# A change to a kernel

A Trainium2 kernel in raw Bass. Each change is traced through the code before it is run; then its result is given, and at the end why.

## The inputs

The reference program's inputs, by name, type and shape:

~~~text
x: float32 [32, 112, 256]
ctx_768: float32 [32, 375, 192]
L0_xattn_Wq: float32 [256, 512]
L0_xattn_Wk: float32 [192, 512]
L0_xattn_Wv: float32 [192, 512]
L0_xattn_Wout: float32 [512, 256]
L0_xattn_bout: float32 [256]
L0_ffn_Wr: float32 [256, 8]
L0_ffn_rb: float32 [8]
L0_ffn_W1: float32 [8, 256, 512]
L0_ffn_W2: float32 [8, 512, 256]
L0_ffn_W3: float32 [8, 256, 512]
L0_ffn_Ws1: float32 [256, 512]
L0_ffn_Ws2: float32 [512, 256]
L0_ffn_Ws3: float32 [256, 512]
~~~

## The kernel

This version passes the check below. Parts that the changes do not touch are left out, as marked.

~~~python
from contextlib import ExitStack
import concourse.bass as bass
from concourse import mybir
F32 = mybir.dt.float32
F32R = mybir.dt.float32r
U32 = mybir.dt.uint32
ALU = mybir.AluOpType
ACT = mybir.ActivationFunctionType
AX = mybir.AxisListType
EPS = 1e-5
def wait(eng, sem, count):
    if not isinstance(count, int) or count > 0:
        eng.wait_ge(sem, count)
# ... lines 14 to 27 left out
        before = among(PROLOGUE)
    else:
        before = among(PROLOGUE) - ("w" in kinds) + among(names_of(1, False)) * p
# ... lines 31 to 51 left out
    before = names_of(p, last)
# ... lines 53 to 60 left out
        before = names_of(*where)
    u = before[at]
    return (False, split_count(*where, u)) if u[0] in "vg" else (True, done_count(*where, u))
def build(nc, x, ctx, Wq, Wk, Wv, Wout, bout, Wr, rb, W1, W2, W3, Ws1, Ws2, Ws3, out):
    B, N, D = x.shape
    _, M, C = ctx.shape
    INNER = Wq.shape[1]
    HEADS, DH = 8, INNER // 8
    E, _, H = W1.shape
    TOKENS = B * N
# ... lines 71 to 80 left out
    CHUNK = 512
    CHUNKS = TOKENS // CHUNK
    TC = CHUNK // 128
# ... lines 84 to 86 left out
    assert CHUNKS == 7 and TILES == 28 and MH == 4
# ... lines 88 to 96 left out
    sem = lambda name: top.enter_context(nc.semaphore(name))
    with top:
# ... lines 99 to 122 left out
        def load_expert(eng, w1, w3, w2, s):
            eng.dma_start(stage[:, 0:1024].rearrange("p (k n) -> p k n", k=2),
                          w1.rearrange("(k p) n -> p k n", p=128)).then_inc(s, 16)
            eng.dma_start(stage[:, 1024:2048].rearrange("p (k n) -> p k n", k=2),
                          w3.rearrange("(k p) n -> p k n", p=128)).then_inc(s, 16)
            eng.dma_start(stage[:, 2048:3072].rearrange("p (k n) -> p k n", k=4),
# ... lines 129 to 131 left out
def attention(nc, g):
# ... lines 133 to 139 left out
    (wr, rb_sb, wr_split, first_logits, router_in, W1, W2, W3, Wr, rb, PIECES, TC, CHUNK, E) = (
        g[k] for k in "wr rb_sb wr_split first_logits router_in W1 W2 W3 Wr rb PIECES TC CHUNK E".split())
# ... lines 142 to 147 left out
    sem = lambda name: own.enter_context(nc.semaphore(name))
    with own:
# ... lines 150 to 217 left out
        def split_lo(eng, n):
            kind, i = AW[n]
            eng.wait_ge(aw_hi, n + 1)
            rows = slice(0, 64) if kind in "kv" and i == 1 else slice(0, 128)
            lo, hi, w = piece(W_LO[kind], kind, i)[rows], piece(W_HI[kind], kind, i)[rows].bitcast(F32), staged(n, kind)[rows]
            if kind == "q":
                eng.scalar_tensor_tensor(lo, w, QSCALE, hi, ALU.mult, ALU.subtract).then_inc(aw_lo[kind], 1)
            else:
                eng.tensor_tensor(lo, w, hi, ALU.subtract).then_inc(aw_lo[kind], 1)
# ... lines 227 to 239 left out
        def rounds(eng, body):
            body(0)
            with eng.Fori(1, PAIRS - 1) as p:
# ... lines 243 to 251 left out
        def _(sp):
            def load_ctx(b, i):
                rows = ctx_rows(b)
                sp.dma_start(ctx_in[i][0:KR, :, 0:192], rows).then_inc(ctx_loaded[i], 16)
                sp.dma_start(ctx_in[i][0:KR, :, 192:256], rows[:, :, 128:192]).then_inc(ctx_loaded[i], 16)
# ... lines 257 to 289 left out
            def load_half(h):
                for n, rows in enumerate((w1_rows, w3_rows)):
                    sp.dma_start(stage[:, 1536 + n * 512:2048 + n * 512],
                                 rows[bass.ds(h, 1), :, :].rearrange("o p n -> p (o n)")).then_inc(half_in, 16)
# ... lines 294 to 347 left out
        def _(pool):
# ... lines 349 to 473 left out
        def _(act):
# ... lines 475 to 694 left out
        def _(dve):
# ... lines 696 to 991 left out
        def _(pe):
# ... lines 993 to 1111 left out
            def scores(p, last, s):
# ... lines 1113 to 1119 left out
                for n, (q, k) in enumerate(((q_hi, k_hi), (q_lo, k_hi), (q_hi, k_lo))):
                    for half in range(2):
                        rows = slice(64 * half, 64 * half + 64)
                        mm = pe.matmul(S_BANKS[0:N, half, 0:ME], q[rows, m, i, :], k[i][rows, m, :],
# ... lines 1124 to 1185 left out
                sums(p, 3)
                run(p, False, "k30")
                run(p, False, "v00")
                run(p, False, "q0")
                scores(p, False, 7)
                sums(p, 4)
                turn_probs(p, 5)
                run(p, False, "w0")
                run(p, False, "v10")
                sums(p, 5)
                run(p, False, "c01")
                run(p, False, "c11")
                turn_probs(p, 6)
            rounds(pe, body)
            p = PAIRS - 1
            scores(p, True, 0)
            run(p, True, "q1")
            run(p, True, "v20")
            run(p, True, "k31")
            turn_probs(p - 1, 7)
            scores(p, True, 1)
            sums(p - 1, 6)
            run(p, True, "k01")
            run(p, True, "k11")
            scores(p, True, 2)
            turn_probs(p, 0)
            sums(p - 1, 7)
            run(p, True, "v21")
            run(p, True, "v11")
            scores(p, True, 3)
            turn_probs(p, 1)
            sums(p, 0)
            run(p, True, "v01")
            turn_probs(p, 2)
            scores(p, True, 4)
            run(p, True, "k21")
            run(p, True, "t0")
            scores(p, True, 5)
            sums(p, 1)
            turn_probs(p, 3)
            run(p, True, "t1")
            run(p, True, "w1")
            sums(p, 2)
            turn_probs(p, 4)
            scores(p, True, 6)
            run(p, True, "g0")
            sums(p, 3)
            run(p, True, "g1")
            turn_probs(p, 5)
            scores(p, True, 7)
            sums(p, 4)
            run(p, True, "u1")
            turn_probs(p, 6)
            run(p, True, "u0")
            sums(p, 5)
            run(p, True, "h1")
            turn_probs(p, 7)
            run(p, True, "h0")
            run(p, True, "r")
            sums(p, 6)
            run(p, True, "y0")
            run(p, True, "y1")
            sums(p, 7)
            run(p, True, "w0")
            run(p, True, "z1")
def experts(nc, g):
    (outf, x1_dram, wsplit, xs_dram, HALVES, ROW, CAP, TOKENS) = (
        g[k] for k in "outf x1_dram wsplit xs_dram HALVES ROW CAP TOKENS".split())
    PAIRS, wr_split, first_logits, rb_sb, x1_stored, first_x, first_rows, z_first, DONE_TILES, x1_second = (
        g[k] for k in "PAIRS wr_split first_logits rb_sb x1_stored xn2 first_rows z_first DONE_TILES x1_second".split())
    (stats, mean_var, var_eps, rstd, minus_half, firstT_hi, firstT_lo) = (
        g[k] for k in "stats2 mean_var2 var_eps2 rstd2 minus_half2 firstT_hi firstT_lo".split())
    (D, E, H, TILES, CHUNK, CHUNKS, TC, MH, PIECES, RSCALE) = (
        g[k] for k in "D E H TILES CHUNK CHUNKS TC MH PIECES RSCALE".split())
    (stage, w_hi1, w_lo1, ident, bank) = (g[k] for k in "stage w_hi1 w_lo1 ident bank".split())
    BLOCK = 128
    BLOCKS = (2 * TOKENS - 1) // BLOCK + E
    SHARED_FIRST = TILES - DONE_TILES
    STEPS = [("S", t) for t in range(DONE_TILES, TILES)] + [("R", j) for j in range(BLOCKS)]
    LAST = len(STEPS)
# ... lines 1266 to 1271 stand in the diff
    sem = lambda name: own.enter_context(nc.semaphore(name))
    with own:
        ring = sb("ring", [128, 2 * SLOT + TILES * D], F32R)
        acc = ring[:, 2 * SLOT:2 * SLOT + TILES * D].bitcast(F32).rearrange("p (t d) -> p t d", d=D)
        moreT_hi = [sb(f"moreT_hi{i}", [128, 2, CHUNK], F32R) for i in range(2)]
        moreT_lo = [sb(f"moreT_lo{i}", [128, 2, CHUNK], F32R) for i in range(2)]
        XT_BUF = [0, 1, 0, 2, 1, 0, 2]
        xT_hi = [([firstT_hi] + moreT_hi)[b] for b in XT_BUF]
        xT_lo = [([firstT_lo] + moreT_lo)[b] for b in XT_BUF]
        hT_hi = [sb(f"hT_hi{i}", [128, MH, BLOCK], F32R) for i in range(2)]
        hT_lo = [sb(f"hT_lo{i}", [128, MH, BLOCK], F32R) for i in range(2)]
        xr_hi = [sb(f"xr_hi{i}", [128, 2, BLOCK], F32R) for i in range(2)]
        xr_lo = [sb(f"xr_lo{i}", [128, 2, BLOCK], F32R) for i in range(2)]
        xg = [sb(f"xg{i}", [128, ROW]) for i in range(4)]
        rows_a = sb("rows_a", [128, TC * 2 * ROW])
        rows = [t.rearrange("p (t i r) -> p t i r", t=TC, i=2)
                for t in (rows_a[:], stage[:, 0:TC * 2 * ROW], first_rows[:])]
        FREE = TC * 2 * ROW
        sil = [stage[:, FREE + i * H:FREE + (i + 1) * H] for i in range(2)]
        hid = [sb(f"hid{i}", [128, H]) for i in range(2)]
        y_sb = [stage[:, FREE + 2 * H + i * D:FREE + 2 * H + (i + 1) * D] for i in range(3)]
        y_sb.append(sb("y_sb3", [128, D])[:])
        nbias = sb("nbias", [128, TC])
        part = sb("part", [128, TC, E])
        logits = sb("logits", [128, TILES, E])
        biased = sb("biased", [128, TC, E])
        top = sb("top", [128, TC, 8])
        top_at = sb("top_at", [128, TC, 8], U32)
        top_atf = sb("top_atf", [128, TC, 2])
        pick = sb("pick", [128, 2, TILES, E])
        both = sb("both", [128, TILES, E], F32R)
        both_sum = sb("both_sum", [128, E])
        seen = sb("seen", [128, CHUNKS + 1, E], F32R)
        at = sb("at", [128, TC, E])
        picked = sb("picked", [128, 2, TC, E])
        slot_f = sb("slot_f", [128, 2, TC])
        slot_u = sb("slot_u", [128, 2, TILES], U32)
        chosen, chosen_e = sb("chosen", [128, 2, TC]), sb("chosen_e", [128, 2, TC])
        most, total, total_inv = sb("most", [128, TC]), sb("total", [128, TC]), sb("total_inv", [128, TC])
        euler = sb("euler", [128, 2, TC])
        dump, earlier = sb("dump", [128, BLOCKS + 1]), sb("earlier", [128, BLOCKS + 1])
        must_f, must_land = sb("must_f", [128, BLOCKS]), sb("must_land", [128, BLOCKS], U32)
        iota_e, base_e, ones_e = sb("iota_e", [128, E]), sb("base_e", [128, E]), sb("ones_e", [128, E])
        iota_p, iota_j = sb("iota_p", [128, 1]), sb("iota_j", [128, BLOCKS])
        upper, ones = sb("upper", [128, 128], F32R), sb("ones", [128, 128], F32R)
        upper_f = sb("upper_f", [128, 128])
        count, blocks_f = sb("count", [128, E]), sb("blocks_f", [128, E])
        blocks_up = sb("blocks_up", [128, E + 1])
        table_rows = sb("table_rows", [128, 3, E])
        past = sb("past", [128, BLOCKS, E])
        past_of = sb("past_of", [128, 3, BLOCKS, E])
        expert1, of_block = sb("expert1", [128, BLOCKS]), sb("of_block", [128, 3, BLOCKS])
        within, first_row = sb("within", [128, BLOCKS]), sb("first_row", [128, BLOCKS])
        row_f, left = sb("row_f", [128, BLOCKS]), sb("left", [128, BLOCKS])
        from_row = sb("from_row", [128, BLOCKS], U32)
        outside = sb("outside", [128, BLOCKS], U32)
        ring_at, ring_need = sb("ring_at", [128, BLOCKS], U32), sb("ring_need", [128, BLOCKS], U32)
        ring_free = sb("ring_free", [128, E + 1], U32)
        last_row, row_end = sb("last_row", [128, 1]), sb("row_end", [128, E], U32)
        zero_row = sb("zero_row", [128, ROW])
        to_row, share = sb("to_row", [128, BLOCKS], U32), sb("share", [128, BLOCKS])
        A3, A1, HT, YB, XB = bank[0:2], bank[2:4], bank[4], bank[5], bank[6:8]
        x1_loaded = [sem(f"x1_loaded{c}") for c in range(CHUNKS)]
        consts, seen_zero, upper_zero, ones_ready = sem("consts"), sem("seen_zero"), sem("upper_zero"), sem("ones_ready")
        stats_done, var_ready, var_eps_ready, rstd_only, nbias_half, rstd_ready, xn_ready = (
            sem(n + "2") for n in "stats_done var_ready var_eps_ready rstd_only nbias_half rstd_ready xn_ready".split())
        xT_made, xT_hi_ready, xT_ready = sem("xT_made"), sem("xT_hi_ready"), sem("xT_ready")
        logits_made, logits_ready = sem("logits_made"), sem("logits_ready")
        route = sem("route")
        both_ready, ranks_made, ranks_read, slots_ready = (
            sem(n) for n in "both_ready ranks_made ranks_read slots_ready".split())
        ids_ready, rows_copied = sem("ids_ready"), sem("rows_copied")
        scattered = [sem(f"scattered{i}") for i in range(3)]
        counts_made, ends_ready, plan_ready = sem("counts_made"), sem("ends_ready"), sem("plan_ready")
        chosen_ready, chosen_exp, shares_ready = sem("chosen_ready"), sem("chosen_exp"), sem("shares_ready")
        z_stored = sem("z_stored")
        a3_made, a1_made, sil_ready, hid_ready = sem("a3_made"), sem("a1_made"), sem("sil_ready"), sem("hid_ready")
        t_made, h_hi_ready, h_ready = sem("t_made"), sem("h_hi_ready"), sem("h_ready")
        y_made, y_added, y_copied = sem("y_made"), sem("y_added"), sem("y_copied")
        xg_in = [sem(f"xg_in{i}") for i in range(4)]
        to_row_ready = sem("to_row_ready")
        xr_made, xr_hi_ready, xr_ready = sem("xr_made"), sem("xr_hi_ready"), sem("xr_ready")
        landed, y_out = sem("landed"), [sem(f"y_out{i}") for i in range(2)]
        ring_in, zero_ready, padded = sem("ring_in"), sem("zero_ready"), sem("padded")
        def shared_done(g):
            return sum(kind == "S" for kind, _ in STEPS[:g])
        def routed_done(g):
            return sum(kind == "R" for kind, _ in STEPS[:g])
        def step_of(j):
            return SHARED_FIRST + j
        block = own.enter_context(nc.Block())
        @block.sync
        def _(sp):
            x1_rows = x1_dram.rearrange("(t p) d -> p t d", p=128)
            for c in [2, 0, 1] + list(range(3, CHUNKS)):
                if c == CHUNKS - 1:
                    for i in range(2):
                        sp.wait_ge(x1_stored[i], 16 * (PAIRS + i))
                ts = slice(max(c * TC, DONE_TILES), (c + 1) * TC)
                sp.dma_start(acc[:, ts, :], x1_rows[:, ts, :]).then_inc(x1_loaded[c], 16)
            def fill(e):
                for k in range(2):
                    cols = slice((e % 3) * SLOT + k * SLOT // 2, (e % 3) * SLOT + (k + 1) * SLOT // 2)
                    sp.dma_start(ring[:, cols].bitcast(F32).rearrange("p (m n) -> p m n", m=PIECES),
                                 wsplit[2 * e + k].rearrange("m p n -> p m n")).then_inc(ring_in, 16)
            def store_z(c):
                ts = slice(max(c * TC, DONE_TILES), (c + 1) * TC)
                sp.wait_ge(y_added, TC * (c + 1) - DONE_TILES)
                sp.dma_start(z_rows[:, ts, :], acc[:, ts, :]).then_inc(z_stored, 16)
            z_rows = outf.rearrange("(t p) d -> p t d", p=128)
            fill(0)
            sp.wait_ge(ring_in, 32)
            fill(1)
            sp.wait_ge(zero_ready, 1)
            for c in range(4):
                store_z(c)
            sp.wait_ge(ends_ready, 1)
            for e in range(E):
                end = sp.value_load(row_end[0:1, e:e + 1], min_val=0, max_val=E * CAP - BLOCK)
                sp.dma_start(xs_dram[bass.ds(end, BLOCK), :], zero_row[:]).then_inc(padded, 16)
            store_z(4)
            sp.wait_ge(plan_ready, 1)
            sp.wait_ge(padded, 16 * E)
            for i in range(3):
                sp.wait_ge(scattered[i], 16 * 2 * TC * ((CHUNKS + 2 - i) // 3))
            for j in range(AHEAD):
                row = sp.value_load(from_row[0:1, j:j + 1], min_val=0, max_val=E * CAP - BLOCK)
                sp.dma_start(xg[j][:], xs_dram[bass.ds(row, BLOCK), :]).then_inc(xg_in[j], 16)
            for c in range(5, CHUNKS):
                store_z(c)
            sp.wait_ge(z_stored, 16 * CHUNKS)
            for e in range(2, E):
                sp.wait_ge(ring_in, 32 * e)
                if e > 2:
                    sp.wait_ge(y_made, sp.value_load(ring_free[0:1, e - 2:e - 1], min_val=1, max_val=LAST))
                fill(e)
            for i in range(2):
                sp.wait_ge(y_out[i], 16 * ((BLOCKS - i + 1) // 2))
        @block.gpsimd
        def _(pool):
            def rstd_of(c):
                if c > 1:
                    pool.wait_ge(var_ready, c - 1)
                    pool.wait_ge(xn_ready, TC * (c - 1))
                    pool.tensor_scalar(var_eps[:], mean_var[:, :, 1], EPS, 1.0, ALU.add, ALU.mult).then_inc(var_eps_ready, 1)
                    pool.wait_ge(var_eps_ready, c - 1)
                    pool.tensor_tensor(rstd[:], var_eps[:], minus_half[:], ALU.pow).then_inc(rstd_only, 1)
                    pool.wait_ge(rstd_only, c - 1)
                pool.tensor_tensor(nbias[:], mean_var[:, :, 0], rstd[:], ALU.mult).then_inc(nbias_half, 1)
                pool.wait_ge(nbias_half, c)
                pool.tensor_scalar(nbias[:], nbias[:], -1.0, None, ALU.mult).then_inc(rstd_ready, 1)
            rstd_of(1)
            pool.iota(iota_e[:], pattern=[[1, E]], base=0, channel_multiplier=0,
                      allow_small_or_imprecise_dtypes=True)
            pool.iota(base_e[:], pattern=[[CAP, E]], base=0, channel_multiplier=0,
                      allow_small_or_imprecise_dtypes=True)
            pool.iota(iota_p[:], pattern=[[0, 1]], base=0, channel_multiplier=1,
                      allow_small_or_imprecise_dtypes=True)
            pool.iota(iota_j[:], pattern=[[1, BLOCKS]], base=0, channel_multiplier=0,
                      allow_small_or_imprecise_dtypes=True)
            pool.iota(dump[:], pattern=[[0, (BLOCKS + 1) // 2], [128, 2]], base=TOKENS, channel_multiplier=1,
                      allow_small_or_imprecise_dtypes=True)
            pool.iota(earlier[:], pattern=[[1, (BLOCKS + 1) // 2], [0, 2]], base=0, channel_multiplier=0,
                      allow_small_or_imprecise_dtypes=True)
            pool.memset(euler[:], 2.718281828459045)
            pool.memset(blocks_up[:], 0.0)
            pool.memset(zero_row[:], 0.0).then_inc(zero_ready, 1)
            pool.memset(ones_e[:], 1.0).then_inc(consts, 1)
            pool.memset(seen[:, 0, :].bitcast(F32), 0.0).then_inc(seen_zero, 1)
            pool.memset(ones[:].bitcast(F32), 1.0).then_inc(ones_ready, 1)
            pool.memset(upper_f[:], 1.0).then_inc(upper_zero, 1)
            pool.wait_ge(upper_zero, 1)
            pool.affine_select(out=upper[:], in_=upper_f[:], compare_op=ALU.is_gt, fill=0.0, base=0,
                               pattern=[[1, 128]], channel_multiplier=-1).then_inc(ones_ready, 1)
            for b in range(2):
                pool.memset(rows[b][:, :, :, D + 2:ROW], 0.0)
            def ids(c):
                if c >= 3:
                    pool.wait_ge(scattered[c % 3], 16 * 2 * TC * (c // 3))
                pool.iota(rows[c % 3][:, :, :, D].bitcast(U32), pattern=[[128, TC], [0, 2]], base=c * CHUNK,
                          channel_multiplier=1).then_inc(ids_ready, 1)
            def scatter_rows(c):
                pool.wait_ge(ids_ready, c + 1)
                if c:
                    pool.wait_ge(xn_ready, TC * c)
                else:
# ... lines 1458 to 1465 stand in the diff
                            in_=rows[c % 3][:, t, i, :], in_offset=None).then_inc(scattered[c % 3], 16)
            def scatter_y(j):
                if 1 <= j < 3:
                    pool.wait_ge(y_out[(j - 1) % 2], 16)
                elif j >= 3:
                    pool.wait_ge(y_out[(j - 1) % 2],
                                 pool.value_load(must_land[0:1, j:j + 1], min_val=16, max_val=16 * BLOCKS))
                    pool.sem_inc(landed, 1)
                if j >= 2:
                    pool.wait_ge(y_out[j % 2], 16 * (j // 2))
                if j == 0:
                    pool.wait_ge(z_stored, 16 * CHUNKS)
                pool.wait_ge(y_copied, j + 1)
                pool.indirect_dma_start(
                    out=outf[:, :], out_offset=bass.IndirectOffsetOnAxis(ap=to_row[:, j:j + 1], axis=0),
                    in_=y_sb[j % 4], in_offset=None, bounds_check=TOKENS - 1, oob_is_err=False,
                    compute_op=ALU.add).then_inc(y_out[j % 2], 16)
            ids(0)
            ids(1)
            pool.wait_ge(rows_copied, TC)
            pool.wait_ge(z_first, 16)
            pool.memset(rows[2][:, :, :, D + 2:ROW], 0.0)
            def exp_of(c):
                pool.wait_ge(chosen_ready, c + 1)
                pool.tensor_tensor(chosen_e[:], euler[:], chosen[:], ALU.pow).then_inc(chosen_exp, 1)
            for c in range(CHUNKS):
                exp_of(c)
                if c + 2 < CHUNKS:
                    rstd_of(c + 2)
                scatter_rows(c)
                if c + 2 < CHUNKS:
                    ids(c + 2)
            pool.wait_ge(plan_ready, 1)
            for j in range(BLOCKS):
                scatter_y(j)
        @block.scalar
        def _(act):
            def silu(g):
                act.wait_ge(a3_made, g + 1)
                wait(act, hid_ready, g - 1)
                act.activation(sil[g % 2], A3[g % 2][:], ACT.Silu).then_inc(sil_ready, 1)
            def hi_of_hidden(g):
                act.wait_ge(t_made, g + 1)
                wait(act, y_made, g - 1)
                act.activation(hT_hi[g % 2][:], HT[:].rearrange("p (m n) -> p m n", m=MH), ACT.Copy).then_inc(h_hi_ready, 1)
            def copy_y(g):
                j = STEPS[g][1]
                act.wait_ge(y_made, g + 1)
                wait(act, y_out[j % 2], 16 * (j // 2 - 1))
                act.wait_ge(to_row_ready, j + 1)
                act.activation(y_sb[j % 4], YB[:, 0:D], ACT.Copy, scale=share[:, j:j + 1]).then_inc(y_copied, 1)
            def hi_of_block(j):
                act.wait_ge(xr_made, j + 1)
                if j >= 2:
                    act.wait_ge(a1_made, step_of(j - 2) + 1)
                act.activation(xr_hi[j % 2][:], XB[j % 2][:, 0:2 * BLOCK].rearrange("p (k n) -> p k n", k=2),
                               ACT.Copy).then_inc(xr_hi_ready, 1)
            def gather(j):
                act.wait_ge(xr_made, j - 3)
                act.wait_ge(to_row_ready, j - 3)
                row = act.value_load(from_row[0:1, j:j + 1], min_val=0, max_val=E * CAP - BLOCK)
                act.dma_start(xg[j % 4][:], xs_dram[bass.ds(row, BLOCK), :]).then_inc(xg_in[j % 4], 16)
            def copies_of_first():
                for t in range(TC):
                    src = first_x[:, t, :].rearrange("p (o d) -> p o d", o=1).to_broadcast([128, 2, D])
                    act.activation(rows[0][:, t, :, 0:D], src, ACT.Copy).then_inc(rows_copied, 1)
            def normed(c):
                act.wait_ge(rstd_ready, c)
                if c == 2:
                    act.wait_ge(z_first, 16)
                if c >= 3:
                    act.wait_ge(scattered[c % 3], 16 * 2 * TC * (c // 3))
                for t in range(TC):
                    x1_rows = acc[:, c * TC + t, :] if c > 1 else x1_second[:, t, :]
                    src = x1_rows.rearrange("p (o d) -> p o d", o=1).to_broadcast([128, 2, D])
                    act.activation(rows[c % 3][:, t, :, 0:D], src, ACT.Identity, bias=nbias[:, t:t + 1],
                                   scale=rstd[:, t:t + 1]).then_inc(xn_ready, 1)
            def hi_of_x(c):
                for k in range(2):
                    act.wait_ge(xT_made, 2 * (c - 1) + k + 1)
                    if c >= 2 and k == 0:
                        before = max([b for b in range(c) if XT_BUF[b] == XT_BUF[c]], default=None)
                        if before is not None:
                            act.wait_ge(a1_made, TC * (before + 1) - DONE_TILES)
                    act.activation(xT_hi[c][:, k, :], XB[k][:], ACT.Copy).then_inc(xT_hi_ready, 1)
            normed(1)
            for g in range(LAST + 2):
                if g >= 2 and STEPS[g - 2][0] == "R":
                    copy_y(g - 2)
                if g < LAST:
                    silu(g)
                if g == 0:
                    copies_of_first()
                if 1 <= g <= LAST:
                    hi_of_hidden(g - 1)
                j = g + 2 - SHARED_FIRST
                if 0 <= j < BLOCKS:
                    hi_of_block(j)
                if AHEAD <= g + AHEAD - SHARED_FIRST < BLOCKS:
                    gather(g + AHEAD - SHARED_FIRST)
                if g < SHARED_FIRST:
                    c, at_step = (g + 3) // 3, (g + 1) % 3
                    if at_step == 0 and c + 1 < CHUNKS:
                        normed(c + 1)
                    if at_step == 1 and 1 <= c < CHUNKS:
                        hi_of_x(c)
        @block.vector
        def _(dve):
            links = [0]
            def statistics(c):
                dve.wait_ge(x1_loaded[c], 16)
                for t in range(TC):
                    last = dve.bn_stats(stats[:, t, :], acc[:, c * TC + t, :])
                last.then_inc(stats_done, 1)
                dve.wait_ge(stats_done, c - 1)
                dve.wait_ge(rstd_ready, c - 1)
                for t in range(TC):
                    last = dve.bn_aggr(mean_var[:, t, :], stats[:, t, :])
                last.then_inc(var_ready, 1)
            def lo_of_x(c):
                for k in range(2):
                    dve.wait_ge(xT_hi_ready, 2 * (c - 1) + k + 1)
                    dve.tensor_tensor(xT_lo[c][:, k, :], XB[k][:], xT_hi[c][:, k, :].bitcast(F32),
                                      ALU.subtract).then_inc(xT_ready, 1)
            def linked(instruction):
                instruction.then_inc(route, 1)
                links[0] += 1
                dve.wait_ge(route, links[0])
            def take_picks(c):
                ts = slice(c * TC, (c + 1) * TC)
                wait(dve, logits_made, c)
                src = (XB[0] if c > 0 else first_logits)[:, 0:TC * 2 * E].rearrange("p (t e) -> p t e", e=2 * E)
                linked(dve.tensor_scalar(part[:], src[:, :, E:], RSCALE, None, ALU.mult))
                dve.scalar_tensor_tensor(logits[:, ts, :], src[:, :, 0:E], RSCALE, part[:],
                                         ALU.mult, ALU.add).then_inc(logits_ready, 1)
                dve.wait_ge(logits_ready, c + 1)
                linked(dve.tensor_tensor(biased[:], logits[:, ts, :],
                                         rb_sb[:].rearrange("p (o e) -> p o e", o=1).to_broadcast([128, TC, E]),
                                         ALU.add))
                for t in range(TC):
                    last = dve.max(top[:, t, :], biased[:, t, :])
                linked(last)
                for t in range(TC):
                    last = dve.max_index(top_at[:, t, :], top[:, t, :], biased[:, t, :])
                linked(last)
                linked(dve.tensor_copy(top_atf[:], top_at[:, :, 0:2]))
                all_e = iota_e[:].rearrange("p (o e) -> p o e", o=1).to_broadcast([128, TC, E])
                for i in range(2):
                    last = dve.tensor_tensor(pick[:, i, ts, :], all_e, top_atf[:, :, i:i + 1].to_broadcast([128, TC, E]),
                                             ALU.is_equal)
                linked(last)
                linked(dve.tensor_tensor(both[:, ts, :], pick[:, 0, ts, :], pick[:, 1, ts, :], ALU.add))
                linked(dve.tensor_reduce(both_sum[:], both[:, ts, :].bitcast(F32).rearrange("p t e -> p e t"), AX.X, ALU.add))
                dve.tensor_tensor(seen[:, c + 1, :], seen[:, c, :].bitcast(F32), both_sum[:],
                                  ALU.add).then_inc(both_ready, 1)
            def take_slots(c):
                ts = slice(c * TC, (c + 1) * TC)
                dve.wait_ge(chosen_exp, c + 1)
                linked(dve.tensor_tensor(total[:], chosen_e[:, 0, :], chosen_e[:, 1, :], ALU.add))
                linked(dve.reciprocal(total_inv[:], total[:]))
                if c >= 3:
                    dve.wait_ge(scattered[c % 3], 16 * 2 * TC * (c // 3))
                dve.tensor_tensor(rows[c % 3][:, :, :, D + 1].rearrange("p t i -> p i t"), chosen_e[:],
                                  total_inv[:].rearrange("p (o t) -> p o t", o=1).to_broadcast([128, 2, TC]),
                                  ALU.mult).then_inc(shares_ready, 1)
                dve.wait_ge(ranks_made, c + 1)
                dve.tensor_tensor(at[:], XB[1][:, 0:TC * E].rearrange("p (t e) -> p t e", t=TC),
                                  base_e[:].rearrange("p (o e) -> p o e", o=1).to_broadcast([128, TC, E]),
                                  ALU.add).then_inc(ranks_read, 1)
                dve.wait_ge(ranks_read, c + 1)
                linked(dve.tensor_tensor(picked[:], pick[:, :, ts, :],
                                         at[:].rearrange("p (o t) e -> p o t e", o=1).to_broadcast([128, 2, TC, E]),
                                         ALU.mult))
                linked(dve.tensor_reduce(slot_f[:], picked[:], AX.X, ALU.add))
                dve.tensor_copy(slot_u[:, :, ts], slot_f[:]).then_inc(slots_ready, 1)
            def plan_experts():
                dve.wait_ge(counts_made, 1)
                linked(dve.tensor_copy(count[:], XB[0][:, 0:E]))
                dve.tensor_tensor(row_end[:], count[:], base_e[:], ALU.add).then_inc(ends_ready, 1)
                linked(dve.tensor_scalar(blocks_f[:], count[:], 1.0 / BLOCK, 0.498, ALU.mult, ALU.add))
                linked(dve.tensor_scalar(blocks_f[:], blocks_f[:], ROUND, None, ALU.add))
                linked(dve.tensor_scalar(blocks_f[:], blocks_f[:], -ROUND, 1.0, ALU.add, ALU.max))
                linked(dve.tensor_tensor_scan(blocks_up[:, 1:E + 1], ones_e[:], blocks_f[:], 0.0, ALU.mult, ALU.add))
                linked(dve.memset(table_rows[:], 0.0))
                linked(dve.memset(table_rows[:, 0, 1:E], 1.0))
                dve.memset(table_rows[:, 0, 3:E:3], -2.0)
                dve.tensor_copy(table_rows[:, 1, 1:E], blocks_f[:, 0:E - 1])
                dve.tensor_copy(table_rows[:, 2, 0:1], count[:, 0:1])
                last = dve.tensor_tensor(table_rows[:, 2, 1:E], count[:, 1:E], count[:, 0:E - 1], ALU.subtract)
                linked(last)
            def plan_blocks():
                linked(dve.tensor_tensor(past[:], iota_j[:].rearrange("p (j o) -> p j o", o=1).to_broadcast([128, BLOCKS, E]),
                                         blocks_up[:, 0:E].rearrange("p (o e) -> p o e", o=1).to_broadcast([128, BLOCKS, E]),
                                         ALU.is_ge))
                for n in range(3):
                    last = dve.tensor_tensor(past_of[:, n], past[:],
                                             table_rows[:, n:n + 1, :].to_broadcast([128, BLOCKS, E]), ALU.mult)
                linked(last)
            def plan_sums():
                dve.tensor_reduce(expert1[:], past[:], AX.X, ALU.add)
                for n in range(3):
                    last = dve.tensor_reduce(of_block[:, n, :], past_of[:, n], AX.X, ALU.add)
                linked(last)
            def plan_rows():
                dve.tensor_scalar(last_row[:], blocks_f[:, E - 1:E], float(BLOCK), float((E - 1) * CAP - BLOCK),
                                  ALU.mult, ALU.add)
                dve.tensor_scalar(ring_at[:], of_block[:, 0, :], float(SLOT), None, ALU.mult)
                dve.tensor_scalar(ring_need[:], expert1[:], 32.0, None, ALU.mult)
                dve.tensor_scalar(ring_free[:], blocks_up[:], float(SHARED_FIRST), None, ALU.add)
                dve.tensor_tensor(within[:], iota_j[:], of_block[:, 1, :], ALU.subtract)
                linked(dve.tensor_scalar(first_row[:], expert1[:], float(CAP), -float(CAP), ALU.mult, ALU.add))
                dve.scalar_tensor_tensor(row_f[:], within[:], float(BLOCK), first_row[:], ALU.mult, ALU.add)
                linked(dve.scalar_tensor_tensor(left[:], within[:], -float(BLOCK), of_block[:, 2, :], ALU.mult, ALU.add))
                dve.tensor_scalar(from_row[:], row_f[:], last_row[:, 0:1], None, ALU.min)
                linked(dve.scalar_tensor_tensor(must_f[:, 1:BLOCKS], within[:, 1:BLOCKS], 0.0, earlier[:, 0:BLOCKS - 1],
                                                ALU.is_le, ALU.add))
                dve.tensor_scalar(must_land[:, 1:BLOCKS], must_f[:, 1:BLOCKS], 16.0, None, ALU.mult)
                dve.scalar_tensor_tensor(outside[:], left[:], iota_p[:, 0:1], dump[:, 0:BLOCKS], ALU.is_le,
                                         ALU.mult).then_inc(plan_ready, 1)
            def take_chosen(c):
                ts = slice(c * TC, (c + 1) * TC)
                linked(dve.tensor_tensor(picked[:], pick[:, :, ts, :],
                                         logits[:, ts, :].rearrange("p (o t) e -> p o t e", o=1).to_broadcast([128, 2, TC, E]),
                                         ALU.mult))
                linked(dve.tensor_reduce(chosen[:], picked[:], AX.X, ALU.add))
                linked(dve.tensor_tensor(most[:], chosen[:, 0, :], chosen[:, 1, :], ALU.max))
                dve.tensor_tensor(chosen[:], chosen[:],
                                  most[:].rearrange("p (o t) -> p o t", o=1).to_broadcast([128, 2, TC]),
                                  ALU.subtract).then_inc(chosen_ready, 1)
            def hidden(g):
                dve.wait_ge(sil_ready, g + 1)
                dve.wait_ge(a1_made, g + 1)
                wait(dve, t_made, g - 1)
                dve.tensor_tensor(hid[g % 2][:], A1[g % 2][:], sil[g % 2], ALU.mult).then_inc(hid_ready, 1)
            def lo_of_hidden(g):
                dve.wait_ge(h_hi_ready, g + 1)
                dve.tensor_tensor(hT_lo[g % 2][:], HT[:].rearrange("p (m n) -> p m n", m=MH),
                                  hT_hi[g % 2][:].bitcast(F32), ALU.subtract).then_inc(h_ready, 1)
            def lo_of_block(j):
                dve.wait_ge(xr_hi_ready, j + 1)
                dve.tensor_tensor(xr_lo[j % 2][:], XB[j % 2][:, 0:2 * BLOCK].rearrange("p (k n) -> p k n", k=2),
                                  xr_hi[j % 2][:].bitcast(F32), ALU.subtract).then_inc(xr_ready, 1)
            def rows_of_block(j):
                dve.wait_ge(xg_in[j % 4], 16 * (j // 4 + 1))
                dve.tensor_tensor(to_row[:, j:j + 1], xg[j % 4][:, D:D + 1].bitcast(U32), outside[:, j:j + 1], ALU.max)
# ... lines 1711 to 1720 left out
            for g in range(LAST + 2):
# ... lines 1722 to 1731 left out
                if g < SHARED_FIRST:
                    c, at_step = (g + 3) // 3, (g + 1) % 3
                    if at_step == 0:
                        if c < CHUNKS:
                            take_picks(c)
                    elif at_step == 1:
                        if c < CHUNKS:
                            lo_of_x(c)
                        if 0 <= c - 1 < CHUNKS:
                            take_chosen(c - 1)
                    elif c + 1 < CHUNKS:
# ... lines 1743 to 1753 left out
        def _(pe):
# ... lines 1755 to 1821 left out
            def turn_rows(c):
# ... lines 1823 to 1826 left out
                for k in range(2):
                    for t in range(TC):
                        mm = pe.transpose(XB[k][:, t * 128:(t + 1) * 128], rows[c % 3][:, t, 0, k * 128:(k + 1) * 128],
# ... lines 1830 to 1840 left out
            def ranks(c):
                pe.wait_ge(both_ready, c + 1)
                wait(pe, xT_ready, 2 * min(c + 1, CHUNKS - 1))
# ... lines 1844 to 1853 left out
            def counts():
                pe.wait_ge(logits_ready, CHUNKS)
                pe.matmul(XB[0][:, 0:E], ones[:], seen[:, CHUNKS, :], start=True, stop=True).then_inc(counts_made, 1)
            for g in range(LAST + 1):
# ... lines 1858 to 1866 left out
                if g < SHARED_FIRST:
                    c, at_step = (g + 3) // 3, (g + 1) % 3
                    if at_step == 1 and c < CHUNKS:
                        turn_rows(c)
                    if at_step == 2 and c < CHUNKS:
# ... lines 1872 to 1900 left out
~~~

## The check

Each version is built for the chip and then run in the instruction-level simulator with its race detector on. The run must end, and the outputs must be finite and agree with the reference within bounds. A version can fail by a data race, a semaphore race, a deadlock, NaN or inf, wrong values, a read of memory that it has not written, or a refusal by the build. The simulator fills memory that was never written with NaN and refuses most reads of bytes that still belong to an earlier tile.

## Change 1, to the kernel above

~~~diff
--- before.py
+++ after.py
@@ -1266,6 +1266,7 @@
     RANK_STEPS = [3 * c + 1 for c in range(CHUNKS)]
     SLOT = PIECES * 1024
     AHEAD = 4
+    IN_FLIGHT = 2
     ROUND = 12582912.0
     own = ExitStack()
     sb = lambda name, shape, dt=F32: own.enter_context(nc.sbuf_tensor(name, shape, dt))
@@ -1458,8 +1459,12 @@
                     pool.wait_ge(rows_copied, TC)
                 pool.wait_ge(shares_ready, c + 1)
                 pool.wait_ge(slots_ready, c + 1)
+                earlier_chunks = 2 * TC * (c // 3)
                 for i in range(2):
                     for t in range(TC):
+                        n = i * TC + t
+                        if n >= IN_FLIGHT:
+                            pool.wait_ge(scattered[c % 3], 16 * (earlier_chunks + n - IN_FLIGHT + 1))
                         pool.indirect_dma_start(
                             out=xs_dram[:, :], out_offset=bass.IndirectOffsetOnAxis(
                                 ap=slot_u[:, i, c * TC + t:c * TC + t + 1], axis=0),
~~~

### Trace

1. The diff, hunk by hunk.
   - Hunk 1 adds the Python constant `IN_FLIGHT = 2`. It touches no memory.
   - Hunk 2, in `scatter_rows(c)` on the pool engine, adds `earlier_chunks = 2 * TC * (c // 3)`, the index `n = i * TC + t`, and for n >= 2 a `pool.wait_ge(scattered[c % 3], 16 * (earlier_chunks + n - IN_FLIGHT + 1))` ahead of the indirect DMA. It touches the three semaphores `scattered[0..2]`. Operands, shapes and buffers stay as they were.

2. Names and legality. `earlier_chunks` does not shadow the tensor `earlier`. `n` is local to the function. The wait takes a positive Python int and runs on the engine that already waits on `scattered[c % 3]` in `ids`. No operand is new, so no build refusal arises here.

3. Base value of each semaphore. TC = CHUNK // 128 = 4, so a chunk issues 2 * 4 = 8 DMAs, each with `.then_inc(scattered[c % 3], 16)`, 128 in all.
   - c = 0, 1, 2: base 0, `earlier_chunks` = 0.
   - c = 3, 4, 5: base 128, `earlier_chunks` = 8, and 16 * 8 = 128.
   - c = 6: base 256, `earlier_chunks` = 16, and 16 * 16 = 256.
   
   The base is in place before the chunk starts: `ids(c)` for c >= 3 waits `16 * 2 * TC * (c // 3)`, which is 128 for c = 3 and 256 for c = 6, earlier on the same engine. The arithmetic agrees.

4. Can a new wait never be met? For c = 0, n = 2 the value is 16 * 1 = 16, with 32 issued. For n = 4 it is 48, with 64 issued. For n = 7 it is 96, with 112 issued. For c = 3, n = 2 it is 144 with 160 issued. For c = 6, n = 7 it is 256 + 96 = 352 with 368 issued. The required value is always one DMA below what has been issued, and those DMAs need nothing further from the pool. Deadlock is closed.

5. Which increments can meet the wait? For c = 0 the pool issues DMA 0 and DMA 1, both on `scattered[0]`, with no wait between them. At n = 2 it waits for 16. The intention is that DMA 0 has landed. The semaphore reaches 16 if DMA 0 completes, if DMA 1 completes first, or from a mixture of their engine increments. Does anything order the two completions? Both are issued from the pool. The Trainium skill's DMA page says that nothing orders DMAs across the 16 engines, that being on one queue does not order completed writes, and that two in-flight DMAs sharing a semaphore let a wait for the first one's count pass on the second's increments. The question therefore stays open as a fault: the wait for 16 can be met by different increments.

6. A middle trip, n = 5, c = 1: five DMAs are issued (80), the wait is for 64. Which DMA is still missing at 64 is not determined. DMAs 3 and 4 may both be outstanding before it, and the previous wait, for 48 at n = 4, did not establish which three had landed either. At n = 7 the wait is for 96 with 112 issued, the same pattern. Each chunk carries six such waits, 42 over seven chunks.

7. How the surrounding waits compare. `sp.wait_ge(scattered[i], 16 * 2 * TC * ((CHUNKS + 2 - i) // 3))` gives 384, 256 and 256, the full totals. `ids`, `normed` and `take_slots` wait for whole-chunk totals (128, 256) before the next user of that slot is issued, so every increment so far is required. `y_out` alternates two semaphores and waits `16 * (j // 2)` before reissuing, one DMA per semaphore in flight. `ring_in` is waited to 32 * e before the next `fill`. These counts require every increment issued so far, in contrast to the new partial ones.

8. Does data depend on the partial waits? Rows buffers are rewritten only after the full totals, and `xs_dram` is read after the full totals. The sources `slot_u` and `rows[c % 3]` are guarded by `ids_ready`, `slots_ready`, `shares_ready`, `xn_ready` or `rows_copied`, all unchanged. No new data race or wrong value follows; the extra delay only holds the pool back.

9. Weighing. The arithmetic is right and memory stays guarded. The remaining fault is the partial wait with two DMAs in flight on one semaphore, present from c = 0, n = 2 on every schedule and visible to a detector that asks which increments satisfy a wait. Doubt remains only about whether the simulator treats same-queue pool DMAs as completing in order, or ignores a wait nothing relies on. The forecast is a semaphore race at the first throttling wait.

Verdict before the run: it fails with a semaphore race (chance of passing: 10 in 100).

### Result

The version failed with a semaphore race.

~~~text
SemaphoreRace: Pool (I-3426) waits for semaphore $198 scattered0 >= 16, which can be met by Pool (I-3420) (incremented it to 16) and also by Pool (I-3423) (incremented it to 32): on hardware the wait may pass after either.
~~~

## Trying a fix

Step 5 found it: Pool I-3426 is the wait at c = 0, n = 2 for `scattered0 >= 16`; I-3420 and I-3423 are DMAs 0 and 1, raising it to 16 and 32. A repair must count every increment issued; waiting per pair needs no new semaphore.

~~~diff
--- before.py
+++ after.py
@@ -1464,6 +1464,6 @@
                     for t in range(TC):
                         n = i * TC + t
-                        if n >= IN_FLIGHT:
-                            pool.wait_ge(scattered[c % 3], 16 * (earlier_chunks + n - IN_FLIGHT + 1))
+                        if n >= IN_FLIGHT and n % IN_FLIGHT == 0:
+                            pool.wait_ge(scattered[c % 3], 16 * (earlier_chunks + n))
                         pool.indirect_dma_start(
                             out=xs_dram[:, :], out_offset=bass.IndirectOffsetOnAxis(
~~~

At n = 2, 4 and 6 the wait now asks for 32, 64 and 96 above the base, exactly what has been issued, so each increment is needed and later ones follow the wait. A chunk still has at most two scatters in flight. The counts need only issued DMAs, so no deadlock appears. Whole-chunk waits keep their totals. The small remaining risk is a fault hidden behind the first message. Chance of passing: 93 in 100.

The patched version passed the check.

The run confirms that with whole-pair counts the check finds no semaphore race or other fault in the simulator; the version was not run on a chip. The patch cures the fault but orders more than a bound of two needs: scatter 2 now waits for scatter 1 as well as scatter 0, so the sliding overlap between pairs is given up. The patch holds the bound within a chunk, not across two chunks. The change did not ensure it even within a chunk, because a mixture of increments from several scatters could meet its count. The try's "must" is too strong: two semaphores used in turn, as `y_out` is, with each wait asking only for the increments on its own semaphore, would keep that overlap.

## Why change 1 failed

The deciding rule stands on the Trainium skill's DMA page: DMAs on one queue are not ordered in completion, and a shared semaphore can reach the first one's count on the second's increments. Before the change, the printed waits on `scattered` asked only for whole-chunk totals.

On a chip the wait could pass early, but in the printed lines only the throttle relies on it. Slot reuse and the first reads of `xs_dram` still wait for full totals, so only the checker objects; not run on a chip.

The trace in hindsight. The forecast was right, and step 5 decided it. Steps 3 and 4 hold as well: the base counts agree and no wait lacks issued increments. The patched version has three throttling waits a chunk, 21 over seven chunks, in place of 42. Step 8's words on reads of `xs_dram` rest, for `gather` on the scalar engine, on `xr_made` and `to_row_ready`, whose increments are in left-out lines. The failing run settles both doubts of step 9: the checker does not take two Pool DMAs on one semaphore as completing in order, and it reports a wait that guards no data.

To carry over. When a throttle waits for part of a count that several DMAs in flight share, check whether the wait needs every increment issued so far on that semaphore. If it does not, a DMA that it did not count can meet it, even when all come from one queue, unless that DMA is ordered after the increments that the wait counted. The wait for `16 * (j // 2 - 1)` in `copy_y` is safe in that way: `scatter_y(j - 2)` waits for the same count before it issues its DMA.
